# GRU, state-space scan, attention and quantised feed-forward over a sequence

A Trainium2 kernel in raw Bass, and a series of changes to it. Each change is traced through the code, then its result is given.

The kernel programs the engines by hand: each engine runs its own instruction list, and semaphores counted with `wait_ge` and `then_inc` order every exchange. Blocks of `TC` time steps run the GRU and the state-space scan, with a hardware loop over the middle blocks and the first and last blocks written out so that set-up and the start of the attention part overlap them. The sum `x2` of the scan output and `xT` is normalised chunk by chunk of `CHUNKS`: PE sums squares into bank 0, ACT takes the inverse root, DVE scales into `xn`, and PE and ACT then form four query and key units that `finish_units` normalises. Attention and the quantised feed-forward layer follow over eight token tiles. PSUM banks and SBUF buffers are reused between stages, so many waits guard the reuse of storage as well as the arrival of data.

## The inputs

The reference program's inputs, by name, type and shape:

~~~text
x: float32 [32, 32, 256]
cond_2048: float32 [32, 256]
L0_cond_W_ih: float32 [256, 768]
L0_cond_W_hh: float32 [256, 768]
L0_cond_b_ih: float32 [768]
L0_cond_b_hh: float32 [768]
L0_attn_W_delta: float32 [256, 128]
L0_attn_W_dt: float32 [128, 256]
L0_attn_b_dt: float32 [256]
L0_attn_W_B: float32 [256, 16]
L0_attn_W_C: float32 [256, 16]
L0_attn_A_log: float32 [256, 16]
L0_attn_D: float32 [256]
L0_cond2_W_emb: float32 [256, 512]
L0_cond2_b_emb: float32 [512]
L0_cond2_g_norm: float32 [256]
L0_cond2_W_qkv: float32 [256, 768]
L0_cond2_g_q: float32 [16]
L0_cond2_g_k: float32 [16]
L0_cond2_W_out: float32 [256, 256]
L0_ffn_w1: float32 [1024, 256]
L0_ffn_b1: float32 [1024]
L0_ffn_ln_g: float32 [1024]
L0_ffn_ln_b: float32 [1024]
L0_ffn_w2: float32 [256, 1024]
L0_ffn_b2: float32 [256]
~~~

## The kernel

This version passes the check below. Parts that the changes do not touch are left out, as marked.

~~~python
from contextlib import ExitStack
import concourse.bass as bass
from concourse import mybir
F32 = mybir.dt.float32
BF16 = mybir.dt.bfloat16
ALU = mybir.AluOpType
ACT = mybir.ActivationFunctionType
AX = mybir.AxisListType
P = 128
B = 32
T = 32
D = 256
Q = D // P
N = 16
R = 128
TC = 4
NBLK = T // TC
STEP = Q * B
BLK = TC * STEP
W = STEP * N
PAD = TC
HEADS = 16
DH = D // HEADS
F = 1024
FK = F // P
TILES = B * T // P
MAGIC = 1.5 * 2.0 ** 23
EPS_Q, EPS_F = 1e-6, 1e-5
LEAST = 1e-5
def count(i, per, more):
    return i * per + more
def build(nc, t_in, out):
    with ExitStack() as ctx:
        def sb(name, shape, dt=F32):
            return ctx.enter_context(nc.sbuf_tensor(name, shape, dt))
        def pb(name, shape, dt=F32):
            return ctx.enter_context(nc.psum_tensor(name, shape, dt))
        def sem(name):
            return ctx.enter_context(nc.semaphore(name))
# ... lines 40 to 232 left out
        xt_ready = sem("xt_ready")
        h_psum = sem("h_psum")
        hb_ready = sem("hb_ready")
        silu_ready = sem("silu_ready")
        gelu_ready = sem("gelu_ready")
        bn_ready = sem("bn_ready")
        mv_ready = sem("mv_ready")
        rs2_ready = sem("rs2_ready")
        yg_ready = sem("yg_ready")
        ysq_ready = sem("ysq_ready")
        ymx_ready = sem("ymx_ready")
        var_ready = sem("var_ready")
        ms_ready = sem("ms_ready")
        rv_ready = sem("rv_ready")
        rm_ready = sem("rm_ready")
        xh_ready = sem("xh_ready")
        pg_ready = sem("pg_ready")
        yd_ready = sem("yd_ready")
        yp_ready = sem("yp_ready")
        ysc_ready = sem("ysc_ready")
        yr_ready = sem("yr_ready")
        yq1 = sem("yq1")
        yq2 = sem("yq2")
        yt_psum = sem("yt_psum")
        yt_ready = sem("yt_ready")
# ... lines 258 to 262 left out
        LOADS_X = [(w_ih, "w_ih"), (cols, "cols")]
        LOADS = [(h_init, "h_init"), (ident, "ident"), (b_hn, "b_hn"), (w_hh, "w_hh"),
                 (w_delta, "w_delta"), (w_bc, "w_bc"), (w_dt, "w_dt"), (a_log, "a_log"), (eye, "eye")]
        LOADS_B = [(w_emb, "w_emb"), (mean_ones, "mean_ones"), (w_out, "w_out"),
                   (w_qkv, "w_qkv"), (head_ones, "head_ones")]
        PROJ = [(g, c0, cn) for c0, cn in ((0, 2 * TC * B), (256, 384), (640, 384)) for g in range(6)]
        AHEAD = 6
        PROJ_BANKS = ys + spare
        SUM_FROM = (0, 0, 3, 8, N)
        def projections(i, s):
            return range(AHEAD + 2 * s, AHEAD + 2 * s + 2) if i == 0 else range(AHEAD + 8 + s, AHEAD + 9 + s)
        DVE_TILES = ((0, 1), (4, 5))
        POOL_TILES = ((2, 3), (6, 7))
        HALF = TILES // 2
        CHUNKS = ((0, T // 2), (T // 2, T))
        UNITS = 2 * Q
        def of_chunk(tile, c):
            return tile.rearrange("p (b t) -> p b t", b=B)[:, :, CHUNKS[c][0]:CHUNKS[c][1]]
        def packed(tile, c):
            t0, t1 = CHUNKS[c]
            return tile[:, 0:(t1 - t0) * B].rearrange("p (b t) -> p b t", b=B)
        def unit_out(u):
            return qT[:, u] if u < Q else k_split[:, u - Q, 0]
        def values_bank(i):
            return 4 * (i % 2) if i < HALF else 0
        def z_bank(i):
            return 4 * (i % 2) if i < HALF else 4
        def hidden_bank(i):
            return 2 if i > HALF and i % 2 else 6
        def wait_normed(engine, i):
            half, n = i // 4, i % 2
            engine.wait_ge(yd_ready if i in DVE_TILES[half] else yp_ready, 2 * half + n + 1)
        @block.sync
        def _(sp):
            sp.dma_start(xT[:, :, 0:256], t_in["xT"][:, :, 0:256]).then_inc(loaded_x, 16)
            for tile, name in LOADS_X:
                sp.dma_start(tile[:], t_in[name]).then_inc(loaded_x, 16)
            for tile, name in LOADS:
                sp.dma_start(tile[:], t_in[name]).then_inc(loaded, 16)
            sp.dma_start(xT[:, :, 256:], t_in["xT"][:, :, 256:]).then_inc(loaded_xr, 16)
            sp.dma_start(w_raw, t_in["w12"]).then_inc(loaded_w, 16)
            for tile, name in LOADS_B:
                sp.dma_start(tile[:], t_in[name]).then_inc(loaded_b, 16)
            for tile, name in ((b1_all, "b1"), (ln_g_all, "ln_g"), (ln_b_all, "ln_b"), (b2_all, "b2")):
                sp.dma_start(tile[:], t_in[name].broadcast_to(list(tile.shape))).then_inc(loaded_b, 16)
            for i in range(TILES):
                sp.wait_ge(out_ready, i + 1)
                sp.dma_start(out[i * P:(i + 1) * P, :], outs[:, i, :]).then_inc(stored, 16)
            sp.wait_ge(stored, 16 * TILES)
        B_IH, B_HH, B_DT, D_SKIP, B_EMB, G_NORM, G_Q, G_K, EVEN = 0, 6, 12, 14, 16, 20, 22, 23, 24
        ALL_B = 16 * (len(LOADS_B) + 4)
        @block.tensor
        def _(pe):
# ... lines 316 to 327 left out
            for k in range(AHEAD):
                project(k)
            pe.wait_ge(loaded, 16 * len(LOADS))
            pe.wait_ge(const_ready, 1)
            def gru(i, par, s):
# ... lines 333 to 362 left out
            def sum_states(i, par, s):
                bank = ys[1 - par]
                if s == 1:
                    pe.wait_ge(read_ready, count(i, 1, -1))
                    pe.wait_ge(read_pool, count(i, 3, -3))
                for n in range(SUM_FROM[s], SUM_FROM[s + 1]):
                    mm = pe.matmul(bank[:, 0:BLK], ident[:],
                                   read[:, 1 - par, :, :, n, :].rearrange("p t q c -> p (t q) c"),
                                   start=(n == 0), stop=(n == N - 1))
                if s == TC - 1:
                    mm.then_inc(y_done, 1)
# ... lines 374 to 380 left out
            def modulation():
# ... lines 382 to 390 left out
                mm.then_inc(emb_psum, 1)
            def mean_squares(c):
                pe.wait_ge(sq_ready, Q * (c + 1))
                if c > 0:
                    pe.wait_ge(uln_ready, UNITS * c)
                for q in range(Q):
                    mm = pe.matmul(packed(banks[:, 0], c), mean_ones[:], packed(sq[:, q], c), start=(q == 0), stop=(q == Q - 1))
                mm.then_inc(ssq_psum, 1)
# ... lines 399 to 407 left out
            def unit_squares(c, u):
# ... lines 409 to 413 left out
                pe.matmul(packed(banks[:, 0], c), head_ones[:], packed(sq[:, u % 2], c), start=True, stop=True).then_inc(ums_psum, 1)
            def units(c, part):
                if part == 0:
                    raw_unit(c, 0)
                    raw_unit(c, 1)
                for u in ((), (0, 1), (2, 3))[part]:
                    unit_squares(c, u)
                    if u + 2 < UNITS:
                        raw_unit(c, u + 2)
            def body(i, par, do_gru, do_prep, do_big, do_y):
                for s in range(TC):
                    if do_gru:
                        gru(i, par, s)
                    if isinstance(i, int) and i < 2:
                        for k in projections(i, s):
                            project(k)
                        if i == 1 and s == 0:
                            modulation()
                    if do_big and s == 0:
                        decay_rates(i, par, 0)
                    if s == 0 and do_prep:
                        if not do_gru:
                            pe.wait_ge(h_ready, T + 1)
                        low_rank(i, par)
                    if do_big and s + 1 < TC:
                        decay_rates(i, par, s + 1)
                    if s == 1 and do_prep:
                        step_size(i, par)
                    if do_y and s > 0:
                        sum_states(i, par, s)
                    if isinstance(i, int) and i == NBLK and s == 1:
                        mean_squares(0)
                    if isinstance(i, int) and i == NBLK + 1 and s < 3:
                        units(0, s)
            body(0, 0, True, False, False, False)
            body(1, 1, True, True, False, False)
            pe.wait_ge(gi_g, len(PROJ))
            pe.wait_ge(rates_ready, Q)
            with pe.Fori(1, NBLK // 2) as m:
                for par in range(2):
                    body(m * 2 + par, par, True, True, True, True)
            body(NBLK, 0, False, True, True, True)
            body(NBLK + 1, 1, False, False, True, True)
            mean_squares(1)
            for i in range(TILES):
                for q in range(Q):
                    at = (i % 2) * D + q * P
                    mm = pe.transpose(banks[:, 4 + i // 2, at:at + P], x2[:, q, i * P:(i + 1) * P], ident[:])
                mm.then_inc(rt_psum, 1)
            for part in range(3):
                units(1, part)
            pe.wait_ge(res_ready, 2)
            for i in range(TILES):
                at = (i % 2) * D
                for q in range(Q):
                    mm = pe.matmul(banks[:, 4 + i // 2, at:at + D], xn[:, q, i * P:(i + 1) * P], w_qkv[:, q, 2 * D:3 * D],
                                   start=(q == 0), stop=(q == Q - 1))
                mm.then_inc(v_psum2, 1)
            def logits(i):
                if i == 0:
                    pe.wait_ge(qk_ready, 6 * len(CHUNKS))
                elif i == 1:
                    pe.wait_ge(v_ready, TILES // 2)
                else:
                    pe.wait_ge(sub_ready, i - 1)
                for half in range(Q):
                    for g in range(4):
                        for r in range(4):
                            c = i * P + 32 * r
                            mm = pe.matmul(banks[32 * r:32 * r + 32, 4 * (i % 2) + g, 64 * half:64 * half + 64],
                                           qT[32 * g:32 * g + 32, half, c:c + 32],
                                           k_split[32 * g:32 * g + 32, half, :, c:c + 32], start=True, stop=True)
                mm.then_inc(s_psum, 1)
            def values(i):
                if i == 0:
# ... lines 489 to 497 left out
                for half in range(Q):
                    for r in range(4):
                        for g in range(4):
                            f = half * P + 32 * g
                            mm = pe.matmul(banks[32 * g:32 * g + 32, values_bank(i) + r, 64 * half:64 * half + 64],
                                           v_tok[32 * r:32 * r + 32, i, f:f + 32],
                                           p_of[32 * r:32 * r + 32, g, half, :], start=True, stop=True)
                mm.then_inc(pv_psum, 1)
# ... lines 506 to 571 left out
        def _(act):
# ... lines 573 to 581 left out
            for k in range(AHEAD):
                project(k)
            act.wait_ge(loaded, 16 * len(LOADS))
            act.activation(a_pos[:], a_log[:], ACT.Exp).then_inc(a_ready_s, 1)
            def weight_sum(k):
# ... lines 587 to 591 left out
                act.activation(unused_abs, w_raw[:, w, half * 1024:(half + 1) * 1024], ACT.Abs,
                               accum_out=w_sum[:, half, w:w + 1]).then_inc(wsum_ready, 1)
            def gru_rz(i, s):
                act.wait_ge(gates_ready, count(i, TC, s + 1))
                act.activation(rz[:], gates[s % 2][:, 0:4 * B], ACT.Tanh, scale=0.5).then_inc(rz_ready, 1)
            def gru_n(i, s):
                act.wait_ge(npre_ready, count(i, TC, s + 1))
                act.activation(n_gate[:], n_pre[:], ACT.Tanh).then_inc(n_ready, 1)
# ... lines 600 to 606 left out
            def copy_low(i, par):
                act.wait_ge(low_psum, count(i, 1, 0))
                act.activation(low[:], prep[1 - par][:, 384:512], ACT.Copy).then_inc(low_ready, 1)
                for q in range(Q):
                    to = x2T[:, q, :, bass.ds(i * TC + (PAD - TC), TC)].rearrange("p b t -> p t b")
# ... lines 612 to 619 left out
            def soft_log(i, par):
                act.wait_ge(spm_ready, count(i, 1, 0))
                act.activation(sp_l[:], sp_e[:], ACT.Ln, bias=1.0).then_inc(spl_ready, 1)
            def spread_steps(i, par):
# ... lines 624 to 626 left out
                for j in range(4):
                    act.activation(steps[32 * j:32 * j + 32, 1 - par, :, :, 32 * j:32 * j + 32].rearrange("p t q b -> p (t q) b"),
                                   deltaT[32 * j:32 * j + 32].rearrange("p t q b -> p (t q) b"), ACT.Copy).then_inc(steps_ready, 1)
            def squares(c):
                for q in range(Q):
                    act.wait_ge(x2c_ready, Q * c + q + 1)
                    if c > 0:
                        act.wait_ge(ums_psum, UNITS * c)
                    act.activation(packed(sq[:, q], c), of_chunk(x2[:, q], c), ACT.Square).then_inc(sq_ready, 1)
            def inverse_rms(c):
                act.wait_ge(ssq_psum, c + 1)
                if c > 0:
                    act.wait_ge(xr_ready, Q * c)
                act.activation(packed(rstd, c), packed(banks[:, 0], c), ACT.Ln, bias=EPS_Q).then_inc(ln_ready, 1)
                act.wait_ge(ln_ready, c + 1)
                act.activation(packed(rstd, c), packed(rstd, c), ACT.Exp, scale=-0.5).then_inc(rstd_ready, 1)
            def take_unit(c, u):
                act.wait_ge(raw_psum, UNITS * c + u + 1)
                act.activation(of_chunk(unit_out(u), c), packed(banks[:, 1 + u % 2], c), ACT.Copy).then_inc(ucp_ready, 1)
                if u >= 2:
                    act.wait_ge(ums_psum, UNITS * c + u - 1)
                act.activation(packed(sq[:, u % 2], c), packed(banks[:, 1 + u % 2], c), ACT.Square).then_inc(usq_ready, 1)
            def unit_log(c, u):
                act.wait_ge(ums_psum, UNITS * c + u + 1)
                if c > 0 and u == 0:
                    act.wait_ge(qk_ready, 6 * c)
                act.activation(packed(rs[u], c), packed(banks[:, 0], c), ACT.Ln, bias=EPS_Q).then_inc(uln_ready, 1)
            def units(c, part):
                if part == 0:
                    take_unit(c, 0)
                    take_unit(c, 1)
                for u in ((), (0, 1), (2, 3))[part]:
                    unit_log(c, u)
                    if u + 2 < UNITS:
                        take_unit(c, u + 2)
                if part == 2:
                    for u in range(UNITS):
                        act.wait_ge(uln_ready, UNITS * c + u + 1)
                        act.activation(packed(rs[u], c), packed(rs[u], c), ACT.Exp, scale=-0.5).then_inc(urs_ready, 1)
            def body(i, par, do_gru, do_prep, do_big):
                for s in range(TC):
                    if do_gru:
                        gru_rz(i, s)
                        gru_n(i, s)
                    if isinstance(i, int) and i < 2:
                        for k in projections(i, s):
                            project(k)
                    if isinstance(i, int) and i == 0 and s >= 2:
                        weight_sum(2 * s - 4)
                        weight_sum(2 * s - 3)
                    if do_big and s == 0:
                        exp_decay(i, 0)
                    if do_prep and s == 0:
                        copy_low(i, par)
                    if do_big and s + 1 < TC:
                        exp_decay(i, s + 1)
                    if do_prep and s == 1:
                        soft_exp(i, par)
                    if do_prep and s == 2:
                        soft_log(i, par)
                    if do_prep and s == 3:
                        spread_steps(i, par)
                    if isinstance(i, int) and i == NBLK and s == 0:
                        squares(0)
                    if isinstance(i, int) and i == NBLK and s == 2:
                        inverse_rms(0)
                    if isinstance(i, int) and i == NBLK + 1 and s < 3:
                        units(0, s)
            body(0, 0, True, False, False)
            body(1, 1, True, True, False)
            with act.Fori(1, NBLK // 2) as m:
                for par in range(2):
                    body(m * 2 + par, par, True, True, True)
            body(NBLK, 0, False, True, True)
            body(NBLK + 1, 1, False, False, True)
            squares(1)
            inverse_rms(1)
            for part in range(3):
                units(1, part)
            for k in range(TILES // 2):
                act.wait_ge(v_psum2, 2 * k + 2)
                act.activation(v_tok[:, 2 * k:2 * k + 2].rearrange("p i c -> p (i c)"), banks[:, 4 + k], ACT.Copy).then_inc(v_ready, 1)
            for i in range(TILES):
                act.wait_ge(sub_ready, i + 1)
                act.activation(e_all[:, i], e_all[:, i], ACT.Exp).then_inc(exp_ready, 1)
            def even_heads(i):
                act.wait_ge(pv_psum, i + 1)
                o_of = banks[:, values_bank(i):values_bank(i) + 4, 0:128].rearrange("p r (h e c) -> p h e r c", h=Q, e=2)
                if i >= 2:
                    act.wait_ge(z_psum, i - 1)
                for half in range(Q):
                    act.activation(oT[:, i % 2, half].rearrange("p (r c) -> p r c", r=4), o_of[:, half, 0], ACT.Copy,
                                   scale=cols[:, EVEN:EVEN + 1]).then_inc(oe_ready, 1)
            def take_z(i):
                act.wait_ge(z_psum, i + 1)
                act.activation(z_tok[:, i], banks[:, z_bank(i), 256:512], ACT.Copy).then_inc(zc_ready, 1)
                act.wait_ge(zc_ready, i + 1)
                if i >= 1:
                    act.wait_ge(zsq_ready, i)
                act.activation(unused[:, 0:D], z_tok[:, i], ACT.Square, accum_out=st[:, 0, i:i + 1]).then_inc(zsq_ready, 1)
            def copy_x(half):
                act.wait_ge(xt_psum, half + 1)
                act.activation(xiT[:, half * HALF:(half + 1) * HALF].rearrange("p i q c -> p (i q c)"), banks[:, 5].bitcast(BF16),
                               ACT.Copy).then_inc(xt_ready, 1)
            def silu(i):
                act.wait_ge(hb_ready, i + 1)
                act.activation(h_act[:, i], h_act[:, i], ACT.Silu).then_inc(silu_ready, 1)
            def gelu(i):
                act.wait_ge(silu_ready, i + 1)
                act.activation(h_act[:, i], h_act[:, i], ACT.Gelu).then_inc(gelu_ready, 1)
            for i in range(TILES):
                even_heads(i)
                if i >= 1:
                    take_z(i - 1)
                if i == HALF:
                    copy_x(0)
                if i > HALF + 1:
                    silu(i - HALF - 2)
            take_z(TILES - 1)
            silu(HALF - 2)
            silu(HALF - 1)
            copy_x(1)
# ... lines 749 to 754 left out
            def square(pair):
                for i in (2 * pair, 2 * pair + 1):
                    wait_normed(act, i)
                    if i >= 1:
                        act.wait_ge(ysq_ready, i)
                    act.activation(unused, h_act[:, i], ACT.Square, accum_out=st2[:, 3, i:i + 1]).then_inc(ysq_ready, 1)
            def scale_round(pair):
                act.wait_ge(ysc_ready, pair + 1)
# ... lines 763 to 766 left out
            def copy_turned(pair):
                for i in (2 * pair, 2 * pair + 1):
                    act.wait_ge(yt_psum, i + 1)
                    act.activation(yiT[:, i % 4].rearrange("p j c -> p (j c)"), banks[:, i % 2].bitcast(BF16), ACT.Copy).then_inc(yt_ready, 1)
            for step, pair in ((square, 0), (square, 1), (scale_round, 0), (square, 2), (scale_round, 1), (copy_turned, 0),
                               (copy_turned, 1), (scale_round, 2), (square, 3), (copy_turned, 2), (scale_round, 3),
# ... lines 773 to 775 left out
        def _(dve):
# ... lines 777 to 779 left out
            def project(k):
# ... lines 781 to 783 left out
                dve.transpose(gi[:, c0 // B:(c0 + cn) // B, at:at + B],
                              giT[:, k % 4, 0:cn].rearrange("p (t b) -> p t b", b=B)).then_inc(gi_g, 1)
            dve.wait_ge(loaded, 16 * len(LOADS))
            dve.tensor_copy(hs[:, 1, TC - 1], h_init[:]).then_inc(h_ready, 1)
            dve.transpose(hg[:, 1, TC - 1, :], h_init[:].rearrange("p q b -> p (q b)")).then_inc(hg_ready, 1)
# ... lines 789 to 816 left out
            def over_n(tile, s):
                return tile[:, s, :].rearrange("p (q c) -> p q c", q=Q).unsqueeze(2).broadcast_to([P, Q, N, 32])
            def states_of(par, s, which):
                at = 2 * N * s + N * which
                return bc[:, par, at:at + N].unsqueeze(1).broadcast_to([P, Q, N]).unsqueeze(3).broadcast_to([P, Q, N, 32])
# ... lines 822 to 827 left out
            def keep(i, par, s):
                dve.wait_ge(decay_ready, count(i, Q * TC, Q * s + 2 * Q - 2 * Q * TC))
                dve.wait_ge(state_ready, count(i, TC, s - TC))
                dve.tensor_tensor(kept[:], decay[:, s % 2], state[:, (s + 1) % 2], ALU.mult).then_inc(kept_ready, 1)
            def read_out(i, par, s):
                dve.wait_ge(state_ready, count(i, TC, s + 1 - TC))
                dve.tensor_tensor(read[:, par, s], state[:, s % 2], states_of(par, s, 1), ALU.mult).then_inc(read_ready, 1)
            def turn_y(i, par):
                dve.wait_ge(y_done, count(i, 1, -1))
                dve.wait_ge(x2_ready, count(i, 1, -1))
                dve.transpose(yT[:].rearrange("p t q b -> p (t q b)"), ys[1 - par][:, 0:BLK]).then_inc(yT_ready, 1)
                add_y(i)
            def add_y(i):
                dve.wait_ge(yT_ready, count(i, 1, -1))
                dve.wait_ge(dh_ready, count(i, 2, -4))
                to = x2T[:, :, :, bass.ds(i * TC + (PAD - 3 * TC), TC)].rearrange("p q b t -> p (q b) t")
                dve.tensor_tensor(to, yT[:].rearrange("p t q b -> p (q b) t"), to, ALU.add).then_inc(x2_ready, 1)
            def make_rates():
                dve.wait_ge(a_ready_s, 1)
                for q in range(Q):
                    dve.tensor_tensor(rates[:, q], a_pos[:, q].unsqueeze(2).broadcast_to([P, N, 32]),
                                      eye[:].unsqueeze(1).broadcast_to([P, N, 32]), ALU.mult).then_inc(rates_ready, 1)
# ... lines 850 to 866 left out
            def quantise_weight(step):
                for w, to in enumerate((w1i[:].rearrange("p q c -> p (q c)"), w2i[:].rearrange("p q c -> p (q c)"))):
# ... lines 869 to 877 left out
                    op.then_inc(wq_done, 1)
            def sum_last(s):
                if s == 0:
                    dve.wait_ge(read_ready, NBLK + 1)
                else:
                    dve.wait_ge(read_pool, (NBLK + 1) * 3 - 3 + s)
                dve.tensor_reduce(y_last[:, s].rearrange("p (q c) -> p q c", q=Q), read[:, 1, s].rearrange("p q n c -> p q c n"),
                                  AX.X, ALU.add).then_inc(ylast_ready, 1)
            def add_block_output(i):
                dve.wait_ge(ylast_ready, TC)
                dve.wait_ge(x2_ready, i - 1)
                dve.transpose(yT[:].rearrange("p t q b -> p (t q b)"), y_last[:].rearrange("p t c -> p (t c)")).then_inc(yT_ready, 1)
                add_y(i)
            def take_x2(c):
                dve.wait_ge(x2_ready, CHUNKS[c][1] // TC + 2)
                if c == 0:
                    dve.wait_ge(mod_ready, Q)
                t0, t1 = CHUNKS[c]
                for q in range(Q):
                    dve.tensor_tensor(of_chunk(x2[:, q], c), x2T[:, q, :, PAD + t0:PAD + t1],
                                      xT[:, q].rearrange("p (t b) -> p b t", b=B)[:, :, t0:t1], ALU.add).then_inc(x2c_ready, 1)
                for q in range(Q):
                    dve.wait_ge(x2c_ready, Q * c + q + 1)
                    dve.tensor_tensor(of_chunk(xn[:, q], c), of_chunk(x2[:, q], c),
                                      mod[:, q].unsqueeze(2).broadcast_to([P, B, t1 - t0]), ALU.mult).then_inc(xm_ready, 1)
            def norm_and_shift(c):
                t0, t1 = CHUNKS[c]
                dve.wait_ge(rstd_ready, c + 1)
                for q in range(Q):
                    dve.wait_ge(xm_ready, Q * c + q + 1)
                    dve.tensor_tensor(of_chunk(xn[:, q], c), of_chunk(xn[:, q], c), packed(rstd, c), ALU.mult).then_inc(xr_ready, 1)
                for q in range(Q):
                    dve.wait_ge(xr_ready, Q * c + q + 1)
                    dve.tensor_tensor(of_chunk(xn[:, q], c), of_chunk(xn[:, q], c),
                                      mod[:, Q + q].unsqueeze(2).broadcast_to([P, B, t1 - t0]), ALU.add).then_inc(xn_ready, 1)
            def finish_units(c):
                if c == 0:
                    dve.wait_ge(small_ready, 6)
                for u in range(UNITS):
                    dve.wait_ge(urs_ready, UNITS * c + u + 1)
                    raw = of_chunk(unit_out(u), c)
                    if u < Q:
                        dve.scalar_tensor_tensor(raw, raw, gq[:, 0:1], packed(rs[u], c), ALU.mult, ALU.mult).then_inc(qk_ready, 1)
                    else:
                        dve.scalar_tensor_tensor(of_chunk(k_split[:, u - Q, 1], c), raw, gk[:, 1:2], packed(rs[u], c),
                                                 ALU.mult, ALU.mult).then_inc(qk_ready, 1)
                        dve.wait_ge(qk_ready, 6 * c + 2 * u - 1)
                        dve.scalar_tensor_tensor(raw, raw, gk[:, 0:1], packed(rs[u], c), ALU.mult, ALU.mult).then_inc(qk_ready, 1)
            def body(i, par, do_gru, do_prep, do_big, do_y):
                if do_big:
                    feed(i, par, 0)
                for s in range(TC):
                    if do_gru:
                        gru_mid(i, par, s)
                    if do_prep and s == 2:
                        dve.wait_ge(spe_ready, count(i, 2, 0))
                        dve.tensor_scalar(sp_e[:], sp_e[:], 1e18, None, ALU.min).then_inc(spm_ready, 1)
                    if do_big and s + 1 < TC:
                        feed(i, par, s + 1)
                    if do_prep and s == 3:
                        dve.wait_ge(spl_ready, count(i, 1, 0))
                        for q in range(Q):
                            dve.scalar_tensor_tensor(
                                deltaT[:, :, q, :],
                                prep[1 - par][:, 128:384].rearrange("p (t q b) -> p t q b", t=TC, q=Q)[:, :, q, :],
                                cols[:, B_DT + q:B_DT + q + 1], sp_l[:, :, q, :], ALU.add, ALU.max).then_inc(delta_ready, 1)
                    if do_gru:
                        gru_end(i, par, s)
                    if do_prep and s == 3:
                        dve.wait_ge(delta_ready, count(i, 2, 0))
                        dve.transpose(delta_g[:, 1 - par].rearrange("p t c -> p (t c)"),
                                      deltaT[:].rearrange("p t q b -> p (t q b)")).then_inc(dg_ready, 1)
                        dve.wait_ge(dg_ready, count(i, 1, 0))
                        dve.tensor_tensor(u_g[:, 1 - par], delta_g[:, 1 - par], hg[:, 1 - par], ALU.mult).then_inc(ug_ready, 1)
                    if isinstance(i, int) and i < 2:
                        for k in projections(i, s):
                            project(k)
                    if isinstance(i, int) and i == 0 and s == 3:
                        make_rates()
                    if isinstance(i, int) and i == 1:
                        if s == 0:
                            set_up()
                        else:
                            quantise_weight(s - 1)
                    if do_big:
                        keep(i, par, s)
                    if do_prep and s == 0:
                        dve.wait_ge(low_ready, count(i, 1, 0))
                        if not (isinstance(i, int) and i < 2):
                            dve.wait_ge(read_pool, count(i, 3, -3))
                        dve.transpose(bc[:, 1 - par], prep[1 - par][:, 0:TC * 2 * N]).then_inc(bc_ready, 1)
                    if do_big and s == 1:
                        read_out(i, par, 0)
                    if isinstance(i, int) and i == NBLK and s == 0:
                        take_x2(0)
                    if isinstance(i, int) and i == NBLK and s == 3:
                        norm_and_shift(0)
                if isinstance(i, int) and i == NBLK + 1:
                    for s in range(TC):
                        sum_last(s)
                if do_y:
                    turn_y(i, par)
            body(0, 0, True, False, False, False)
            body(1, 1, True, True, False, False)
            dve.wait_ge(wq_done, 6)
            with dve.Fori(1, NBLK // 2) as m:
                for par in range(2):
                    body(m * 2 + par, par, True, True, True, True)
            body(NBLK, 0, False, True, True, True)
            body(NBLK + 1, 1, False, False, True, True)
            add_block_output(NBLK + 2)
            take_x2(1)
            finish_units(0)
            norm_and_shift(1)
            dve.wait_ge(rt_psum, TILES)
            for h in range(2):
                dve.tensor_tensor(res[:, 4 * h:4 * h + 4], banks[:, 4 + 2 * h:6 + 2 * h].rearrange("p k (i c) -> p (k i) c", c=D),
                                  b2_all[:].unsqueeze(1).broadcast_to([P, 4, D]), ALU.add).then_inc(res_ready, 1)
            finish_units(1)
            def less_max(i):
                s_of = banks[:, 4 * (i % 2):4 * (i % 2) + 4, 0:128].rearrange("p g (h c) -> p g h c", c=32)
                dve.wait_ge(s_psum, i + 1)
                dve.tensor_reduce(mx[:, i].rearrange("p (g h) -> p g h", g=4), s_of, AX.X, ALU.max).then_inc(mx_ready, 1)
                dve.wait_ge(mx_ready, i + 1)
                dve.tensor_tensor(e_all[:, i].rearrange("p (g h c) -> p g h c", g=4, c=32), s_of,
                                  mx[:, i].rearrange("p (g h) -> p g h", g=4).unsqueeze(3).broadcast_to([P, 4, 4, 32]),
                                  ALU.subtract).then_inc(sub_ready, 1)
            def invert_sums(i):
                dve.wait_ge(exp_ready, i + 1)
                dve.tensor_reduce(den[:, i], e_all[:, i].rearrange("p (h c) -> p h c", c=32), AX.X, ALU.add).then_inc(den_ready, 1)
                dve.wait_ge(den_ready, i + 1)
                dve.reciprocal(den[:, i], den[:, i]).then_inc(inv_ready, 1)
            def turn_probs(i):
                dve.wait_ge(p_ready, i + 1)
                if i >= 4:
                    dve.wait_ge(pv_psum, i - 3)
                dve.transpose(pT[:, i % 4], e_all[:, i]).then_inc(pT_ready, 1)
# ... lines 1015 to 1021 left out
            def largest_z(i):
                dve.wait_ge(zc_ready, i + 1)
                dve.tensor_reduce(st[:, 1, i:i + 1], z_tok[:, i], AX.X, ALU.max, apply_absolute_value=True).then_inc(zmx_ready, 1)
            AFTER = 2
# ... lines 1026 to 1033 left out
            def x_scales(half):
                at = slice(half * HALF, (half + 1) * HALF)
                dve.wait_ge(zsq_ready, (half + 1) * HALF)
                dve.wait_ge(zmx_ready, (half + 1) * HALF)
                dve.tensor_scalar(st[:, 2, at], st[:, 0, at], 1.0 / D, EPS_F, ALU.mult, ALU.add).then_inc(zms_ready, 1)
                dve.wait_ge(rz_root_ready, half + 1)
                dve.tensor_tensor(st[:, 4, at], st[:, 1, at], st[:, 3, at], ALU.mult).then_inc(xs, 1)
                dve.wait_ge(xs, 5 * half + 1)
                dve.tensor_scalar(st[:, 4, at], st[:, 4, at], LEAST, None, ALU.max).then_inc(xs, 1)
                dve.wait_ge(xs, 5 * half + 2)
                dve.reciprocal(st[:, 5, at], st[:, 4, at]).then_inc(xs, 1)
                dve.tensor_scalar(st[:, 6, at], st[:, 4, at], 1.0 / 127.0, w_scale[:, 0:1], ALU.mult, ALU.mult).then_inc(xs, 1)
                dve.wait_ge(xs, 5 * half + 4)
                dve.scalar_tensor_tensor(st[:, 7, at], st[:, 5, at], 127.0, st[:, 3, at], ALU.mult, ALU.mult).then_inc(xs, 1)
            def quantise_x(half):
                dve.wait_ge(xs, 5 * half + 5)
                tiles = range(half * HALF, (half + 1) * HALF)
                for i in tiles:
                    dve.tensor_scalar(x_rnd[:, i], z_tok[:, i], st[:, 7, i:i + 1], MAGIC, ALU.mult, ALU.add).then_inc(xr1, 1)
                dve.wait_ge(xr1, tiles[-1] + 1)
                dve.tensor_scalar(x_int[:, tiles[0]:tiles[-1] + 1], x_rnd[:, tiles[0]:tiles[-1] + 1], -MAGIC, None,
                                  ALU.add).then_inc(xr2, 1)
# ... lines 1056 to 1075 left out
            def two(k, pair):
                return st2[:, k, 2 * pair:2 * pair + 2]
            def moments(half):
                tiles = range(half * TILES // 2, (half + 1) * TILES // 2)
                for i in tiles:
                    dve.wait_ge(gelu_ready, i + 1)
                    for n in range(2):
                        dve.bn_stats(bn[:, i, n], h_act[:, i, n * 512:(n + 1) * 512]).then_inc(bn_ready, 1)
                for i in tiles:
                    dve.wait_ge(bn_ready, 2 * i + 2)
                    dve.bn_aggr(mv[:, i], bn[:, i].rearrange("p n c -> p (n c)")).then_inc(mv_ready, 1)
                dve.wait_ge(mv_ready, tiles[-1] + 1)
                dve.tensor_scalar(st2[:, 0, tiles[0]:tiles[-1] + 1], mv[:, tiles[0]:tiles[-1] + 1, 1], EPS_F, None,
                                  ALU.add).then_inc(var_ready, 1)
            def normalise_for_pool(half):
                dve.wait_ge(rv_ready, half + 1)
                for i in POOL_TILES[half]:
                    dve.tensor_scalar(h_act[:, i], h_act[:, i], mv[:, i, 0:1], st2[:, 1, i:i + 1], ALU.subtract,
                                      ALU.mult).then_inc(xh_ready, 1)
            def normalise(half):
                for k, i in enumerate(DVE_TILES[half]):
                    dve.scalar_tensor_tensor(h_act[:, i], h_act[:, i], mv[:, i, 0:1], ln_g_all[:], ALU.subtract,
                                             ALU.mult).then_inc(yg_ready, 1)
                for k, i in enumerate(DVE_TILES[half]):
                    dve.wait_ge(yg_ready, 2 * half + k + 1)
                    dve.scalar_tensor_tensor(h_act[:, i], h_act[:, i], st2[:, 1, i:i + 1], ln_b_all[:], ALU.mult,
                                             ALU.add).then_inc(yd_ready, 1)
            def largest(pair):
                for i in (2 * pair, 2 * pair + 1):
                    wait_normed(dve, i)
                    dve.tensor_reduce(st2[:, 4, i:i + 1], h_act[:, i], AX.X, ALU.max, apply_absolute_value=True).then_inc(ymx_ready, 1)
            def mean_square(pair):
                dve.wait_ge(ysq_ready, 2 * pair + 2)
                dve.tensor_scalar(two(3, pair), two(3, pair), 1.0 / F, EPS_F, ALU.mult, ALU.add).then_inc(ms_ready, 1)
            def token_scales(pair):
                dve.wait_ge(rm_ready, pair + 1)
                dve.wait_ge(ymx_ready, 2 * pair + 2)
# ... lines 1113 to 1120 left out
            def to_integers(pair):
                for i in (2 * pair, 2 * pair + 1):
                    dve.wait_ge(yr_ready, i + 1)
                    if i >= 4:
                        dve.wait_ge(yt_psum, i - 3)
                    dve.tensor_scalar(y_int[:, i % 4], h_act[:, i], -MAGIC, None, ALU.add).then_inc(yq2, 1)
            def finish(pair):
                for i in (2 * pair, 2 * pair + 1):
# ... lines 1129 to 1141 left out
        def _(pool):
# ... lines 1143 to 1170 left out
            def body(i, par):
                add_fed(i, par, 0)
                add_fed(i, par, 1)
                read_out(i, par, 1)
                add_fed(i, par, 2)
                read_out(i, par, 2)
                add_fed(i, par, 3)
                read_out(i, par, 3)
# ... lines 1179 to 1187 left out
            for half in range(2):
                at = slice(half * HALF, (half + 1) * HALF)
                pool.wait_ge(zms_ready, half + 1)
                pool.tensor_tensor(st[:, 3, at], st[:, 2, at], half_m[:, at], ALU.pow).then_inc(rz_root_ready, 1)
            def inverse_roots(done, n, ready, from_row, to_row, at):
                pool.wait_ge(done, n)
                pool.tensor_tensor(st2[:, to_row, at], st2[:, from_row, at], half_m[:, at], ALU.pow).then_inc(ready, 1)
            def of_variances(half):
                inverse_roots(var_ready, half + 1, rv_ready, 0, 1, slice(half * TILES // 2, (half + 1) * TILES // 2))
            def of_squares(pair):
                inverse_roots(ms_ready, pair + 1, rm_ready, 3, 5, slice(2 * pair, 2 * pair + 2))
            def gain_and_bias(n):
                i = (POOL_TILES[0] + POOL_TILES[1])[n]
                pool.wait_ge(xh_ready, n + 1)
                pool.tensor_tensor(h_act[:, i], h_act[:, i], ln_g_all[:], ALU.mult).then_inc(pg_ready, 1)
                pool.wait_ge(pg_ready, n + 1)
                pool.tensor_tensor(h_act[:, i], h_act[:, i], ln_b_all[:], ALU.add).then_inc(yp_ready, 1)
            for step, which in ((of_variances, 0), (gain_and_bias, 0), (gain_and_bias, 1), (of_variances, 1), (of_squares, 0),
                                (gain_and_bias, 2), (of_squares, 1), (gain_and_bias, 3), (of_squares, 2), (of_squares, 3)):
                step(which)
def lay_out(inputs):
# ... lines 1209 to 1211 left out
    def rows(w):
        return w.reshape(-1, P, w.shape[1]).transpose(1, 0, 2)
    def columns(v):
        return v.reshape(-1, P).T
    return {
# ... lines 1217 to 1222 left out
        "cols": np.concatenate([columns(g[k]) for k in ("L0_cond_b_ih", "L0_cond_b_hh", "L0_attn_b_dt", "L0_attn_D", "L0_cond2_b_emb",
                                                          "L0_cond2_g_norm")]
                               + [np.tile(g["L0_cond2_g_q"], P // DH)[:, None], np.tile(g["L0_cond2_g_k"], P // DH)[:, None],
# ... lines 1226 to 1234 left out
        "eye": np.tile(np.eye(32, dtype=np.float32), (4, 1)),
    }
def kernel(**inputs):
# ... lines 1238 to 1242 left out
    t_in = {k[3:]: nc.dram_tensor(k, a.shape, mybir.dt.from_np(a.dtype), kind="ExternalInput").ap()
            for k, a in arrays.items()}
    out = nc.dram_tensor("out_0", (B * T, D), F32, kind="ExternalOutput").ap()
# ... lines 1246 to 1249 left out
~~~

## The check

Each version is built for the chip and then run in the instruction-level simulator with its race detector on. The run must end, and the outputs must be finite and agree with the reference within bounds. A version can fail by a data race (a PSUM bank conflict among them), a semaphore race, a deadlock, NaN or inf, wrong values, a read of memory that it has not written, or a refusal by the build. The simulator fills memory that was never written with NaN and refuses most reads of bytes that still belong to an earlier tile.

## Change 1, to the kernel above

~~~diff
--- before.py
+++ after.py
@@ -274,7 +274,7 @@
         DVE_TILES = ((0, 1), (4, 5))
         POOL_TILES = ((2, 3), (6, 7))
         HALF = TILES // 2
-        CHUNKS = ((0, T // 2), (T // 2, T))
+        CHUNKS = ((0, 16), (16, 24), (24, T))
         UNITS = 2 * Q
         def of_chunk(tile, c):
             return tile.rearrange("p (b t) -> p b t", b=B)[:, :, CHUNKS[c][0]:CHUNKS[c][1]]
@@ -443,8 +443,13 @@
                         sum_states(i, par, s)
                     if isinstance(i, int) and i == NBLK and s == 1:
                         mean_squares(0)
-                    if isinstance(i, int) and i == NBLK + 1 and s < 3:
-                        units(0, s)
+                    if isinstance(i, int) and i == NBLK and s == 3:
+                        units(0, 0)
+                    if isinstance(i, int) and i == NBLK + 1:
+                        if s < 2:
+                            units(0, s + 1)
+                        if s == 3:
+                            mean_squares(1)
             body(0, 0, True, False, False, False)
             body(1, 1, True, True, False, False)
             pe.wait_ge(gi_g, len(PROJ))
@@ -454,7 +459,9 @@
                     body(m * 2 + par, par, True, True, True, True)
             body(NBLK, 0, False, True, True, True)
             body(NBLK + 1, 1, False, False, True, True)
-            mean_squares(1)
+            for part in range(3):
+                units(1, part)
+            mean_squares(2)
             for i in range(TILES):
                 for q in range(Q):
                     at = (i % 2) * D + q * P
@@ -473,7 +480,7 @@
                 if i == 0:
                     pe.wait_ge(qk_ready, 6 * len(CHUNKS))
                 elif i == 1:
-                    pe.wait_ge(v_ready, TILES // 2)
+                    pe.wait_ge(v_ready, TILES)
                 else:
                     pe.wait_ge(sub_ready, i - 1)
                 for half in range(Q):
@@ -690,8 +697,13 @@
                         squares(0)
                     if isinstance(i, int) and i == NBLK and s == 2:
                         inverse_rms(0)
-                    if isinstance(i, int) and i == NBLK + 1 and s < 3:
-                        units(0, s)
+                    if isinstance(i, int) and i == NBLK and s == 3:
+                        units(0, 0)
+                    if isinstance(i, int) and i == NBLK + 1 and s < 2:
+                        units(0, s + 1)
+                    if isinstance(i, int) and i == NBLK + 1 and s == 3:
+                        squares(1)
+                        inverse_rms(1)
             body(0, 0, True, False, False)
             body(1, 1, True, True, False)
             with act.Fori(1, NBLK // 2) as m:
@@ -699,13 +711,15 @@
                     body(m * 2 + par, par, True, True, True)
             body(NBLK, 0, False, True, True)
             body(NBLK + 1, 1, False, False, True)
-            squares(1)
-            inverse_rms(1)
             for part in range(3):
                 units(1, part)
-            for k in range(TILES // 2):
-                act.wait_ge(v_psum2, 2 * k + 2)
-                act.activation(v_tok[:, 2 * k:2 * k + 2].rearrange("p i c -> p (i c)"), banks[:, 4 + k], ACT.Copy).then_inc(v_ready, 1)
+            squares(2)
+            inverse_rms(2)
+            for part in range(3):
+                units(2, part)
+            for i in range(TILES):
+                act.wait_ge(v_psum2, i + 1)
+                act.activation(v_tok[:, i], banks[:, 4 + i % 2, 0:D], ACT.Copy).then_inc(v_ready, 1)
             for i in range(TILES):
                 act.wait_ge(sub_ready, i + 1)
                 act.activation(e_all[:, i], e_all[:, i], ACT.Exp).then_inc(exp_ready, 1)
@@ -972,9 +986,16 @@
                         take_x2(0)
                     if isinstance(i, int) and i == NBLK and s == 3:
                         norm_and_shift(0)
-                if isinstance(i, int) and i == NBLK + 1:
-                    for s in range(TC):
-                        sum_last(s)
+                    if isinstance(i, int) and i == NBLK + 1 and s == 0:
+                        take_x2(1)
+                    if isinstance(i, int) and i == NBLK + 1 and s == 2:
+                        finish_units(0)
+                        sum_last(0)
+                        sum_last(1)
+                    if isinstance(i, int) and i == NBLK + 1 and s == 3:
+                        sum_last(2)
+                        norm_and_shift(1)
+                        sum_last(3)
                 if do_y:
                     turn_y(i, par)
             body(0, 0, True, False, False, False)
@@ -986,14 +1007,14 @@
             body(NBLK, 0, False, True, True, True)
             body(NBLK + 1, 1, False, False, True, True)
             add_block_output(NBLK + 2)
-            take_x2(1)
-            finish_units(0)
-            norm_and_shift(1)
+            take_x2(2)
+            norm_and_shift(2)
+            finish_units(1)
             dve.wait_ge(rt_psum, TILES)
             for h in range(2):
                 dve.tensor_tensor(res[:, 4 * h:4 * h + 4], banks[:, 4 + 2 * h:6 + 2 * h].rearrange("p k (i c) -> p (k i) c", c=D),
                                   b2_all[:].unsqueeze(1).broadcast_to([P, 4, D]), ALU.add).then_inc(res_ready, 1)
-            finish_units(1)
+            finish_units(2)
             def less_max(i):
                 s_of = banks[:, 4 * (i % 2):4 * (i % 2) + 4, 0:128].rearrange("p g (h c) -> p g h c", c=32)
                 dve.wait_ge(s_psum, i + 1)
~~~

The change splits `CHUNKS` into three, moves parts of the chunk work into the last blocks, and makes ACT copy `v_tok` one tile at a time from `banks[:, 4 + i % 2, 0:D]`. Two things are to be checked: whether PE calls `units` once for each chunk that ACT's `units` takes, and whether each `v_tok` copy reads the bank that the value matmul of its tile wrote.

After the blocks PE runs `units(1, part)` for three parts, then `mean_squares(2)`, the transposes, and the old loop, which again calls `units(1, part)`. ACT takes chunks 0, 1 and 2. PE's three rounds raise `ums_psum` twelve times, so `unit_log(2, u)` finds its counts of 9 to 12 although PE never formed the units of chunk 2.

The repeat also loses an order. Only after `mean_squares(2)` has raised `ssq_psum` to 3 does ACT's `inverse_rms(2)` read `packed(banks[:, 0], 2)`. `unit_squares(1, u)` writes `packed(banks[:, 0], 1)`, the same 256 columns. The counts it awaits follow from 1 and `u` and were all reached in the first round, before that `Ln` could start. PE can write bank 0 during ACT's read, a collision by the PSUM page of the Trainium skill.

The value matmul of tile 1 writes `banks[:, 4 + i // 2, at:at + D]`, bank 4 from column 256, and its copy reads bank 5 from column 0. Only tile 0 agrees. This second fault comes later, since the value loop follows the repeated `units`.

Verdict: it fails with a data race.

Result: the version failed with a data race.

~~~text
PsumBankConflict: PSUM bank conflict (core 0): PE WRITE(banks) and the earlier Activation READ(banks) both use PSUM bank 0, partitions 0-31, and nothing orders them: the earlier instruction is Activation instruction #274 and engine PE is only synchronized with Activation instructions through #273. Two engines may not access one 2048-byte PSUM bank within the same 32-partition quadrant at the same time, reads included and whether or not their bytes overlap (here partitions 0-127 on Activation and 0-127 on PE): the bank is one single-ported RAM per partition and the hardware does not arbitrate. On trn2 the NEFF runs to completion and NRT reports TRAINIUM_NC_ERROR_TYPE_PSUM_COLLISION (NRT_EXEC_COMPLETED_WITH_ERR, code 1004), a colliding read can return corrupted data and a colliding Activation or DVE write is mostly dropped; measured for every pairing of a PE write, an Activation read or write and a DVE read or write in one block, clean across quadrants and across banks. Order the two with a semaphore wait, or put them on different banks. (neuron-cc's scheduler fences such pairs, in a pass concourse does not run; Tile serializes the accesses to each PSUM bank.)
[cut]
~~~

## Change 2, to the kernel above

~~~diff
--- before.py
+++ after.py
@@ -274,7 +274,7 @@
         DVE_TILES = ((0, 1), (4, 5))
         POOL_TILES = ((2, 3), (6, 7))
         HALF = TILES // 2
-        CHUNKS = ((0, T // 2), (T // 2, T))
+        CHUNKS = ((0, 16), (16, 24), (24, T))
         UNITS = 2 * Q
         def of_chunk(tile, c):
             return tile.rearrange("p (b t) -> p b t", b=B)[:, :, CHUNKS[c][0]:CHUNKS[c][1]]
@@ -443,8 +443,13 @@
                         sum_states(i, par, s)
                     if isinstance(i, int) and i == NBLK and s == 1:
                         mean_squares(0)
-                    if isinstance(i, int) and i == NBLK + 1 and s < 3:
-                        units(0, s)
+                    if isinstance(i, int) and i == NBLK and s == 3:
+                        units(0, 0)
+                    if isinstance(i, int) and i == NBLK + 1:
+                        if s < 2:
+                            units(0, s + 1)
+                        if s == 3:
+                            mean_squares(1)
             body(0, 0, True, False, False, False)
             body(1, 1, True, True, False, False)
             pe.wait_ge(gi_g, len(PROJ))
@@ -454,26 +459,29 @@
                     body(m * 2 + par, par, True, True, True, True)
             body(NBLK, 0, False, True, True, True)
             body(NBLK + 1, 1, False, False, True, True)
-            mean_squares(1)
+            for part in range(3):
+                units(1, part)
+            mean_squares(2)
             for i in range(TILES):
                 for q in range(Q):
                     at = (i % 2) * D + q * P
                     mm = pe.transpose(banks[:, 4 + i // 2, at:at + P], x2[:, q, i * P:(i + 1) * P], ident[:])
                 mm.then_inc(rt_psum, 1)
             for part in range(3):
-                units(1, part)
+                units(2, part)
             pe.wait_ge(res_ready, 2)
             for i in range(TILES):
-                at = (i % 2) * D
-                for q in range(Q):
-                    mm = pe.matmul(banks[:, 4 + i // 2, at:at + D], xn[:, q, i * P:(i + 1) * P], w_qkv[:, q, 2 * D:3 * D],
+                if i >= 2:
+                    pe.wait_ge(v_ready, i - 1)
+                for q in range(Q):
+                    mm = pe.matmul(banks[:, 4 + i % 2, 0:D], xn[:, q, i * P:(i + 1) * P], w_qkv[:, q, 2 * D:3 * D],
                                    start=(q == 0), stop=(q == Q - 1))
                 mm.then_inc(v_psum2, 1)
             def logits(i):
                 if i == 0:
                     pe.wait_ge(qk_ready, 6 * len(CHUNKS))
                 elif i == 1:
-                    pe.wait_ge(v_ready, TILES // 2)
+                    pe.wait_ge(v_ready, TILES)
                 else:
                     pe.wait_ge(sub_ready, i - 1)
                 for half in range(Q):
@@ -690,8 +698,13 @@
                         squares(0)
                     if isinstance(i, int) and i == NBLK and s == 2:
                         inverse_rms(0)
-                    if isinstance(i, int) and i == NBLK + 1 and s < 3:
-                        units(0, s)
+                    if isinstance(i, int) and i == NBLK and s == 3:
+                        units(0, 0)
+                    if isinstance(i, int) and i == NBLK + 1 and s < 2:
+                        units(0, s + 1)
+                    if isinstance(i, int) and i == NBLK + 1 and s == 3:
+                        squares(1)
+                        inverse_rms(1)
             body(0, 0, True, False, False)
             body(1, 1, True, True, False)
             with act.Fori(1, NBLK // 2) as m:
@@ -699,13 +712,15 @@
                     body(m * 2 + par, par, True, True, True)
             body(NBLK, 0, False, True, True)
             body(NBLK + 1, 1, False, False, True)
-            squares(1)
-            inverse_rms(1)
             for part in range(3):
                 units(1, part)
-            for k in range(TILES // 2):
-                act.wait_ge(v_psum2, 2 * k + 2)
-                act.activation(v_tok[:, 2 * k:2 * k + 2].rearrange("p i c -> p (i c)"), banks[:, 4 + k], ACT.Copy).then_inc(v_ready, 1)
+            squares(2)
+            inverse_rms(2)
+            for part in range(3):
+                units(2, part)
+            for i in range(TILES):
+                act.wait_ge(v_psum2, i + 1)
+                act.activation(v_tok[:, i], banks[:, 4 + i % 2, 0:D], ACT.Copy).then_inc(v_ready, 1)
             for i in range(TILES):
                 act.wait_ge(sub_ready, i + 1)
                 act.activation(e_all[:, i], e_all[:, i], ACT.Exp).then_inc(exp_ready, 1)
@@ -972,9 +987,16 @@
                         take_x2(0)
                     if isinstance(i, int) and i == NBLK and s == 3:
                         norm_and_shift(0)
-                if isinstance(i, int) and i == NBLK + 1:
-                    for s in range(TC):
-                        sum_last(s)
+                    if isinstance(i, int) and i == NBLK + 1 and s == 0:
+                        take_x2(1)
+                    if isinstance(i, int) and i == NBLK + 1 and s == 2:
+                        finish_units(0)
+                        sum_last(0)
+                        sum_last(1)
+                    if isinstance(i, int) and i == NBLK + 1 and s == 3:
+                        sum_last(2)
+                        norm_and_shift(1)
+                        sum_last(3)
                 if do_y:
                     turn_y(i, par)
             body(0, 0, True, False, False, False)
~~~

The change splits `CHUNKS` into three, moves chunk work into the last blocks on PE, ACT and DVE, and routes the value matmuls through banks 4 and 5. Two things are to be checked: whether DVE writes every chunk of `x2` and `xn` before ACT and PE read it, and whether `finish_units` scales each chunk of `qT` and `k_split` exactly once.

DVE calls `take_x2(1)` in `body(NBLK + 1, ...)` and again after `add_block_output(NBLK + 2)`; `take_x2(2)` has no call. The calls for chunks 0 and 1 leave `x2c_ready` at 4. In the repeat DVE issues both sums into `x2`, and `dve.wait_ge(x2c_ready, Q * c + q + 1)` then asks for 3, reached before the repeat began. The multiply into `xn` reads `x2[:, 0]` with no wait on the sum just issued, a race by the check.

By the VectorE page of the Trainium skill, one intervening Vector op removed the stale reads measured, and the sum for `q = 1` lies between. A chip is harmed elsewhere: the repeat lifts `x2c_ready` to 6, so `squares(2)` passes while steps 24 to 31 of `x2` were never summed.

`finish_units(0)` also runs twice, then `finish_units(1)`. Chunk 0 of `qT` and of `k_split[:, u - Q, 0]` is scaled in place twice and chunk 2 never, yet `qk_ready` reaches 18. This second fault stands behind the repeated `take_x2(1)` in DVE's list.

Verdict: it fails with a data race.

Result: the version failed with a data race.

~~~text
RaceCondition: Single-core race (core 0)
READ(giT) without proper synchronization with prior op WRITE(giT) which is DVE instruction #434, but this READ is only synchronized with DVE instructions through #432.
Prior Instruction I-2952 : DVE TensorTensor wait:S[x2_ready]>=8 out=[dt.float32@giT_set+16:[[2048, 128], [32, 32], [1, 8]]] in=[dt.float32@x2T_set+20:[[2304, 128], [36, 32], [1, 8]], dt.float32@xT_set+512:[[2048, 128], [1, 32], [32, 8]]] op=AluOpType.add  update:S[x2c_ready]++1
Current Instruction I-2955 : DVE TensorTensor wait:S[x2c_ready]>=3 out=[dt.float32@gi_set+16:[[8192, 128], [32, 32], [1, 8]]] in=[dt.float32@giT_set+16:[[2048, 128], [32, 32], [1, 8]], dt.float32@mod_set:[[128, 128], [1, 32], [0, 8]]] op=AluOpType.mult  update:S[xm_ready]++1
~~~

## Change 3, to the kernel above

~~~diff
--- before.py
+++ after.py
@@ -274,7 +274,7 @@
         DVE_TILES = ((0, 1), (4, 5))
         POOL_TILES = ((2, 3), (6, 7))
         HALF = TILES // 2
-        CHUNKS = ((0, T // 2), (T // 2, T))
+        CHUNKS = ((0, 16), (16, 24), (24, T))
         UNITS = 2 * Q
         def of_chunk(tile, c):
             return tile.rearrange("p (b t) -> p b t", b=B)[:, :, CHUNKS[c][0]:CHUNKS[c][1]]
@@ -443,8 +443,13 @@
                         sum_states(i, par, s)
                     if isinstance(i, int) and i == NBLK and s == 1:
                         mean_squares(0)
-                    if isinstance(i, int) and i == NBLK + 1 and s < 3:
-                        units(0, s)
+                    if isinstance(i, int) and i == NBLK and s == 3:
+                        units(0, 0)
+                    if isinstance(i, int) and i == NBLK + 1:
+                        if s < 2:
+                            units(0, s + 1)
+                        if s == 3:
+                            mean_squares(1)
             body(0, 0, True, False, False, False)
             body(1, 1, True, True, False, False)
             pe.wait_ge(gi_g, len(PROJ))
@@ -454,26 +459,29 @@
                     body(m * 2 + par, par, True, True, True, True)
             body(NBLK, 0, False, True, True, True)
             body(NBLK + 1, 1, False, False, True, True)
-            mean_squares(1)
+            for part in range(3):
+                units(1, part)
+            mean_squares(2)
             for i in range(TILES):
                 for q in range(Q):
                     at = (i % 2) * D + q * P
                     mm = pe.transpose(banks[:, 4 + i // 2, at:at + P], x2[:, q, i * P:(i + 1) * P], ident[:])
                 mm.then_inc(rt_psum, 1)
             for part in range(3):
-                units(1, part)
+                units(2, part)
             pe.wait_ge(res_ready, 2)
             for i in range(TILES):
-                at = (i % 2) * D
-                for q in range(Q):
-                    mm = pe.matmul(banks[:, 4 + i // 2, at:at + D], xn[:, q, i * P:(i + 1) * P], w_qkv[:, q, 2 * D:3 * D],
+                if i >= 2:
+                    pe.wait_ge(v_ready, i - 1)
+                for q in range(Q):
+                    mm = pe.matmul(banks[:, 4 + i % 2, 0:D], xn[:, q, i * P:(i + 1) * P], w_qkv[:, q, 2 * D:3 * D],
                                    start=(q == 0), stop=(q == Q - 1))
                 mm.then_inc(v_psum2, 1)
             def logits(i):
                 if i == 0:
                     pe.wait_ge(qk_ready, 6 * len(CHUNKS))
                 elif i == 1:
-                    pe.wait_ge(v_ready, TILES // 2)
+                    pe.wait_ge(v_ready, TILES)
                 else:
                     pe.wait_ge(sub_ready, i - 1)
                 for half in range(Q):
@@ -690,8 +698,13 @@
                         squares(0)
                     if isinstance(i, int) and i == NBLK and s == 2:
                         inverse_rms(0)
-                    if isinstance(i, int) and i == NBLK + 1 and s < 3:
-                        units(0, s)
+                    if isinstance(i, int) and i == NBLK and s == 3:
+                        units(0, 0)
+                    if isinstance(i, int) and i == NBLK + 1 and s < 2:
+                        units(0, s + 1)
+                    if isinstance(i, int) and i == NBLK + 1 and s == 3:
+                        squares(1)
+                        inverse_rms(1)
             body(0, 0, True, False, False)
             body(1, 1, True, True, False)
             with act.Fori(1, NBLK // 2) as m:
@@ -699,13 +712,15 @@
                     body(m * 2 + par, par, True, True, True)
             body(NBLK, 0, False, True, True)
             body(NBLK + 1, 1, False, False, True)
-            squares(1)
-            inverse_rms(1)
             for part in range(3):
                 units(1, part)
-            for k in range(TILES // 2):
-                act.wait_ge(v_psum2, 2 * k + 2)
-                act.activation(v_tok[:, 2 * k:2 * k + 2].rearrange("p i c -> p (i c)"), banks[:, 4 + k], ACT.Copy).then_inc(v_ready, 1)
+            squares(2)
+            inverse_rms(2)
+            for part in range(3):
+                units(2, part)
+            for i in range(TILES):
+                act.wait_ge(v_psum2, i + 1)
+                act.activation(v_tok[:, i], banks[:, 4 + i % 2, 0:D], ACT.Copy).then_inc(v_ready, 1)
             for i in range(TILES):
                 act.wait_ge(sub_ready, i + 1)
                 act.activation(e_all[:, i], e_all[:, i], ACT.Exp).then_inc(exp_ready, 1)
@@ -972,9 +987,16 @@
                         take_x2(0)
                     if isinstance(i, int) and i == NBLK and s == 3:
                         norm_and_shift(0)
-                if isinstance(i, int) and i == NBLK + 1:
-                    for s in range(TC):
-                        sum_last(s)
+                    if isinstance(i, int) and i == NBLK + 1 and s == 0:
+                        take_x2(1)
+                    if isinstance(i, int) and i == NBLK + 1 and s == 2:
+                        finish_units(0)
+                        sum_last(0)
+                        sum_last(1)
+                    if isinstance(i, int) and i == NBLK + 1 and s == 3:
+                        sum_last(2)
+                        norm_and_shift(1)
+                        sum_last(3)
                 if do_y:
                     turn_y(i, par)
             body(0, 0, True, False, False, False)
@@ -986,14 +1008,14 @@
             body(NBLK, 0, False, True, True, True)
             body(NBLK + 1, 1, False, False, True, True)
             add_block_output(NBLK + 2)
-            take_x2(1)
-            finish_units(0)
-            norm_and_shift(1)
+            take_x2(2)
+            norm_and_shift(2)
+            finish_units(1)
             dve.wait_ge(rt_psum, TILES)
             for h in range(2):
                 dve.tensor_tensor(res[:, 4 * h:4 * h + 4], banks[:, 4 + 2 * h:6 + 2 * h].rearrange("p k (i c) -> p (k i) c", c=D),
                                   b2_all[:].unsqueeze(1).broadcast_to([P, 4, D]), ALU.add).then_inc(res_ready, 1)
-            finish_units(1)
+            finish_units(2)
             def less_max(i):
                 s_of = banks[:, 4 * (i % 2):4 * (i % 2) + 4, 0:128].rearrange("p g (h c) -> p g h c", c=32)
                 dve.wait_ge(s_psum, i + 1)
~~~

The change splits `CHUNKS` into three, moves chunk work into the last blocks on all three engines, and alternates the value matmuls between banks 4 and 5. Two things are to be checked: whether the reordered waits among `mean_squares`, `inverse_rms`, `norm_and_shift` and `finish_units` can all be met, and whether `v_ready` keeps each bank's value tile intact until ACT has copied it.

In the last block DVE issues `take_x2(1)` at `s == 0`, giving `x2c_ready` 4. ACT and PE finish `units(0, ...)` at `s == 1`, giving `ums_psum`, `uln_ready` and `urs_ready` 4. That meets `finish_units(0)` at `s == 2`, and at `s == 3` `squares(1)` and then `mean_squares(1)`. `inverse_rms(1)` needs `xr_ready` 2, from `norm_and_shift(0)` one block earlier, and releases `norm_and_shift(1)`.

ACT's `units(1, ...)` needs `qk_ready` 6, already given by `finish_units(0)`. DVE issues `take_x2(2)` and `norm_and_shift(2)` before `finish_units(1)`, so `squares(2)`, `mean_squares(2)` and `inverse_rms(2)` must need nothing from the latter, and none of them awaits `qk_ready`. It then supplies the `qk_ready` 12 that `unit_log(2, 0)` awaits. None of these waits leads back to itself.

Value tile `i` goes to bank `4 + i % 2`, shared with tile `i - 2`. PE first waits for `v_ready` at `i - 1`, the increment of tile `i - 2`'s copy; ACT copies tile `i` only at `v_psum2` `i + 1`. `logits(1)`, which writes banks 4 to 7, waits for all eight copies. Each tile survives until copied.

Verdict: it passes the check.

Result: the version passed the check.

## Change 4, on top of change 3

~~~diff
--- before.py
+++ after.py
@@ -481,7 +481,7 @@
                 if i == 0:
                     pe.wait_ge(qk_ready, 6 * len(CHUNKS))
                 elif i == 1:
-                    pe.wait_ge(v_ready, TILES)
+                    pe.wait_ge(v_ready, TILES // 2)
                 else:
                     pe.wait_ge(sub_ready, i - 1)
                 for half in range(Q):
~~~

The change lowers the `v_ready` count that PE awaits before `logits(1)` from `TILES` to `TILES // 2`. Two things are to be checked: whether every ACT copy out of banks 4 and 5 has finished before `logits(1)` writes there, and whether every tile of `v_tok` is in place before `values` reads it.

ACT makes eight `v_tok` copies, one `v_ready` increment each, and tile `i` is read from bank `4 + i % 2`. PE's value loop awaits `i - 1`, so at `i = 7` PE holds a count of 6: the copies of tiles 0 to 5 are done. `logits(1)` now asks for `TILES // 2`, 4, which already holds. `logits(0)` waits on `qk_ready` 18, and `finish_units(2)` rests on ACT work issued before any copy, so it adds nothing.

The first matmul of `logits(1)` writes bank 4, partitions 0 to 31, columns 0 to 63. The copy of tile 6 reads bank 4 on all partitions, columns 0 to 255, and its completion is the seventh increment. No count that PE is shown to await stands for it, so write and read can meet in one bank and quadrant. Tile 7 in bank 5 is exposed likewise.

`values(i)` reads `v_tok` for its own tile. The count of 6 vouches for tiles 0 to 5. For tile 6 the PSUM page of the Trainium skill says a colliding read mostly gets wrong data, so `v_tok[:, 6]` is not safely in place.

Verdict: it fails with a data race.

Result: the version failed with a data race.

~~~text
PsumBankConflict: PSUM bank conflict (core 0): PE WRITE(banks) and the earlier Activation READ(banks) both use PSUM bank 4, partitions 0-31, and nothing orders them: the earlier instruction is Activation instruction #298 and engine PE is only synchronized with Activation instructions through #297. Two engines may not access one 2048-byte PSUM bank within the same 32-partition quadrant at the same time, reads included and whether or not their bytes overlap (here partitions 0-127 on Activation and 0-31 on PE): the bank is one single-ported RAM per partition and the hardware does not arbitrate. On trn2 the NEFF runs to completion and NRT reports TRAINIUM_NC_ERROR_TYPE_PSUM_COLLISION (NRT_EXEC_COMPLETED_WITH_ERR, code 1004), a colliding read can return corrupted data and a colliding Activation or DVE write is mostly dropped; measured for every pairing of a PE write, an Activation read or write and a DVE read or write in one block, clean across quadrants and across banks. Order the two with a semaphore wait, or put them on different banks. (neuron-cc's scheduler fences such pairs, in a pass concourse does not run; Tile serializes the accesses to each PSUM bank.)
[cut]
~~~
